# A change to a kernel

A Trainium2 kernel in raw Bass. Each change is traced through the code before it is run; then its result is given, and at the end why.

## The inputs

From the reference program:

~~~python
kernel_name = 'mk_gnn_ffn_d1_gnn_r8_44c1ef'
~~~

The reference program's inputs, by name, type and shape:

~~~text
x: float32 [6250, 256]
src: int32 [100000]
dst: int32 [100000]
edge_attr_64: float32 [100000, 64]
L0_gnn_W: float32 [256, 256]
L0_gnn_A: float32 [1, 576]
L0_ffn_Wr: float32 [256, 8]
L0_ffn_br: float32 [8]
L0_ffn_W1: float32 [8, 256, 256]
L0_ffn_b1: float32 [8, 256]
L0_ffn_g1: float32 [8, 256]
L0_ffn_be1: float32 [8, 256]
L0_ffn_m1: float32 [8, 256]
L0_ffn_v1: float32 [8, 256]
L0_ffn_W2: float32 [8, 256, 256]
L0_ffn_b2: float32 [8, 256]
L0_ffn_g2: float32 [8, 256]
L0_ffn_be2: float32 [8, 256]
L0_ffn_m2: float32 [8, 256]
L0_ffn_v2: float32 [8, 256]
L0_ffn_Wo: float32 [8, 256, 256]
L0_ffn_bo: float32 [8, 256]
~~~

## The kernel

This version passes the check below. Parts that the changes do not touch are left out, as marked.

~~~python
from contextlib import ExitStack
import concourse.bass as bass
from concourse import mybir
F32 = mybir.dt.float32
F32R = mybir.dt.float32r
BF16 = mybir.dt.bfloat16
I32 = mybir.dt.int32
U32 = mybir.dt.uint32
ALU = mybir.AluOpType
ACT = mybir.ActivationFunctionType
AX = mybir.AxisListType
NODES, EDGES, F, EDIM, EXPERTS = 6250, 100000, 256, 64, 8
NB = 125
NB_HALF = (NB + 1) // 2
BLOCKS = NODES // NB
GROUPS = BLOCKS // 2
TILES = 17
CAP = TILES * 128
ROW = F + 2
KC = F // 128
SPAN = 32
ROWS_D = EDGES // SPAN
PS = 125
CB = 5
CHUNKS = BLOCKS // CB
ALPHA, LN_EPS, BN_EPS = 0.2, 1e-5, 1e-3
FAR = 1e30
HI, LO = 0, 1
STAGED = 6
PRODUCTS = ((HI, HI), (HI, LO), (LO, HI))
NT_ROUNDS = [(0, 6), (6, 12), (12, 17)]
SLOTS = 24
FRAMES = 3
BLOCK_STEPS = {
# ... lines 35 to 38 left out
GROUP_STEPS = {
# ... lines 40 to 42 left out
AGG_PARTS = [(0, 6), (6, 12), (12, 17)]
FIRST_LAYER = {1: 32, 2: 36, 3: 40}
def timetable():
    steps, layers = {}, {}
    for name, slot in BLOCK_STEPS.items():
        for q in range(2):
            steps.setdefault(slot + q * (SLOTS // 2), []).append((name, q))
    for name, slot in GROUP_STEPS.items():
        steps.setdefault(slot, []).append((name, 0))
    for layer, slot in FIRST_LAYER.items():
        for e in range(EXPERTS):
            layers[slot + 3 * e] = (layer, e)
    return steps, layers
STEPS, LAYERS = timetable()
def gnn_ffn_program(nc, x, src, dst, edge_attr, gnn_W, gnn_A, Wr, br, W1, b1, g1, be1, m1, v1,
                    W2, b2, g2, be2, m2, v2, Wo, bo, out):
    table = nc.dram_tensor("table", (NODES, ROW), F32, kind="Internal").ap()
    dst_rows = dst.rearrange("(r s) -> r s", s=SPAN)
    x_blocks = x.rearrange("(b p) f -> p b f", p=NB)
    table_blocks = table.rearrange("(b p) f -> p b f", p=NB)
    with ExitStack() as ctx:
        def sb(name, shape, dt=F32):
            return ctx.enter_context(nc.sbuf_tensor(name, shape, dt))
        def sem(name):
            return ctx.enter_context(nc.semaphore(name))
        def pair(name):
            return [sem(f"{name}{q}") for q in range(2)]
        def bank(name, dt=F32):
            return ctx.enter_context(nc.psum_tensor(name, [128, 2048 // (2 if dt == BF16 else 4)], dt))
        w1 = sb("w1", [128, 2, EXPERTS * KC, F], F32R)
        w2 = sb("w2", [128, 2, EXPERTS * KC, F], F32R)
        wo = sb("wo", [128, 2, EXPERTS * KC, F], F32R)
        gwT = sb("gwT", [128, KC, F])
        a_cols = sb("a_cols", [128, 2 * KC])
        a_e = sb("a_e", [128, EDIM])
        wr = sb("wr", [128, KC, EXPERTS])
        br_row = sb("br_row", [1, EXPERTS])
        bo_sb = sb("bo_sb", [EXPERTS, F])
        bn_cols = sb("bn_cols", [128, 4, EXPERTS * KC])
        ident = sb("ident", [128, 128])
        ident_b = sb("ident_b", [128, 128], BF16)
        ones = sb("ones", [128, 128])
        eps_ln = sb("eps_ln", [128, 1])
# ... lines 86 to 94 left out
        start_col = sb("start_col", [BLOCKS, 1])
        starts = sb("starts", [1, BLOCKS], I32)
        mv = sb("mv", [NB, 2, CB, 2])
        std = sb("std", [NB, 2, CB])
        rstd = sb("rstd", [NB, 2, CB])
        nmr = sb("nmr", [NB, 2, CB])
        dots = sb("dots", [NB, 2, 2, CB])
        sdst = sb("sdst", [NB, BLOCKS])
        sdst_r = sb("sdst_r", [NB, BLOCKS])
        sdst3 = sb("sdst3", [NB, BLOCKS, 3], BF16)
        node_ids = sb("node_ids", [128, NB, TILES], BF16)
        block_base = sb("block_base", [128, 2])
        two_blocks = sb("two_blocks", [128, 1])
        dst_l = sb("dst_l", [128, TILES], BF16)
        src_t = sb("src_t", [128, 2, TILES], I32)
        dst_t = sb("dst_t", [128, 2, TILES], I32)
        attr = sb("attr", [128, 2, TILES, EDIM])
        rows = sb("rows", [128, 2, TILES, ROW])
        early = rows.rearrange("p q j f -> p (q j f)")
        XC, TR = 2 * CB * F, 2 * CB * ROW
        xc = early[0:NB, 0:XC].rearrange("p (q b f) -> p q b f", q=2, b=CB)
        tr = early[0:NB, XC:XC + TR].rearrange("p (q b f) -> p q b f", q=2, b=CB)
        s_edge = sb("s_edge", [128, TILES])
        t_edge = sb("t_edge", [128, 2, TILES])
        other = sb("other", [128, 2, NB, TILES], BF16)
        masked = sb("masked", [128, NB_HALF, TILES])
        colmax = sb("colmax", [128, NB])
        mine_T = sb("mine_T", [NB, TILES, 128], BF16)
# ... lines 123 to 136 left out
        xn = sb("xn", [NB, 2, F])
# ... lines 138 to 147 left out
        h1 = sb("h1", [128, 2, 2, KC, 2 * NB], F32R)
        h2 = sb("h2", [128, 2, 2, KC, 2 * NB], F32R)
        h_mem = sb("h_mem", [128, 2, 512])
        h_full = h_mem[:, :, 0:KC * 2 * NB].rearrange("p l (c n) -> p l c n", c=KC)
        acc = sb("acc", [NB, 2, F])
        gw = h_mem[:, 0, :].rearrange("p (c f) -> p c f", c=KC)
        a_wide = h_mem[:, 1, :].rearrange("p (k n) -> p k n", k=2 * KC)
        junk = xn
        w_staged = early[:, XC + TR:XC + TR + STAGED * KC * F].rearrange("p (n c f) -> p n c f", n=STAGED, c=KC)
        ids_i = early[:, XC + TR:XC + TR + NB * TILES].bitcast(I32)
        R = EXPERTS * KC
        wgt_mem = wgt.rearrange("p j n -> p (j n)")
        bn = wgt_mem[0:R, 0:16 * 128].rearrange("p (k n) -> p k n", n=128)
        bn_in, bn_tmp, bn_rows = bn[:, 0:10], bn[:, 10:12], bn[:, 12:16]
        st6 = wgt_mem[0:NB, 16 * 128:16 * 128 + 12 * CB].rearrange("p (q b k) -> p q b k", q=2, k=6)
        masked_mem = masked.rearrange("p n j -> p (n j)")
        SAMPLES = EDGES // PS // SPAN
        HALF = BLOCKS * SAMPLES // 2
        below = masked_mem[0:PS, 0:HALF].bitcast(BF16).rearrange("p (b n) -> p b n", b=BLOCKS)
        window = masked_mem[0:BLOCKS, HALF:HALF + SPAN].bitcast(I32)
        in_row = masked_mem[0:BLOCKS, HALF + SPAN:HALF + 2 * SPAN]
        dst_all = mine_T.rearrange("p j e -> p (j e)")[0:PS, 0:2 * EDGES // PS].bitcast(I32)
        u_rows = acc
        p_agg = bank("p_agg")
        p_nt = [bank("p_nt0", BF16), bank("p_nt1", BF16)]
        p_att = bank("p_att")
        p_mix = bank("p_mix")
        p_l1 = bank("p_l1")
        p_l2 = bank("p_l2")
        p_l3 = bank("p_l3")
        l_gnn = sem("l_gnn")
        l_dst = sem("l_dst")
        l_bn = sem("l_bn")
        l_small = sem("l_small")
        l_w = sem("l_w")
        w_hi_ready = sem("w_hi_ready")
        w_split = sem("w_split")
        l_x = pair("l_x")
        consts_ready = sem("consts_ready")
        gwT_done = sem("gwT_done")
        awide_ready = sem("awide_ready")
        u_done = sem("u_done")
        gw_copied = sem("gw_copied")
        counts_ready = sem("counts_ready")
        counts_summed = sem("counts_summed")
        row_ready = sem("row_ready")
        window_loaded = sem("window_loaded")
# ... lines 195 to 199 left out
        bn_turned = sem("bn_turned")
        bn_cols_ready = sem("bn_cols_ready")
        stats_ready = sem("stats_ready")
        std_ready = sem("std_ready")
        rstd_ready = sem("rstd_ready")
        table_rows = sem("table_rows")
        table_dots = sem("table_dots")
        table_stored = pair("table_stored")
        edges_loaded = pair("edges_loaded")
        x_loaded = pair("x_loaded")
        products_ready = pair("products_ready")
        gathered = pair("gathered")
        other_ready = pair("other_ready")
        nt_done = sem("nt_done")
# ... lines 214 to 253 left out
        out_stored = sem("out_stored")
        def wait(eng, semaphore, value):
            if not isinstance(value, int) or value > 0:
                eng.wait_ge(semaphore, value)
        def over_groups(eng, attention, experts, behind=0):
            def frame(i, ages):
                for s in range(SLOTS):
                    for age in ages:
                        if s + age * SLOTS - behind in LAYERS:
                            experts(i - age, *LAYERS[s + age * SLOTS - behind])
                    for age in ages:
                        for what, q in STEPS.get(s + age * SLOTS, []):
                            attention(i - age, what, q)
# ... lines 267 to 272 left out
        block = ctx.enter_context(nc.Block())
        @block.sync
        def _(sp):
            sp.dma_start(gw, gnn_W.rearrange("(c p) f -> p c f", p=128)).then_inc(l_gnn, 16)
            sp.dma_start(a_cols[:], gnn_A[0, 0:2 * F].rearrange("(c p) -> p c", p=128), allow_slow_non_contiguous=True).then_inc(l_gnn, 16)
            sp.dma_start(a_e[:], gnn_A[0:1, 2 * F:2 * F + EDIM].broadcast_to([128, EDIM])).then_inc(l_gnn, 16)
            sp.dma_start(xc[:, 0], x_blocks[:, 0:CB, :]).then_inc(l_x[0], 16)
            sp.dma_start(dst_all, dst.rearrange("(p n) -> p n", p=PS)).then_inc(l_dst, 16)
            sp.dma_start(xc[:, 1], x_blocks[:, CB:2 * CB, :]).then_inc(l_x[1], 16)
            for n, a in enumerate((b1, g1, be1, m1, v1, b2, g2, be2, m2, v2)):
                sp.dma_start(bn_in[:, n, :], a.rearrange("e (c p) -> (e c) p", p=128)).then_inc(l_bn, 16)
            sp.dma_start(wr[:], Wr.rearrange("(c p) e -> p c e", p=128)).then_inc(l_small, 16)
            sp.dma_start(br_row[:], br.rearrange("(o e) -> o e", o=1)).then_inc(l_small, 16)
            sp.dma_start(bo_sb[:], bo).then_inc(l_small, 16)
            def store_rows(c, q, last=False):
                sp.wait_ge(table_dots, c + 1)
                sp.dma_start(table_blocks[:, bass.ds(c * CB, CB), :], tr[:, q]).then_inc(table_stored[q], 16)
                if not last:
                    sp.dma_start(xc[:, q], x_blocks[:, bass.ds(c * CB + 2 * CB, CB), :]).then_inc(l_x[q], 16)
            sp.wait_ge(consts_ready, 1)
            with sp.Fori(0, CHUNKS // 2 - 1) as i:
                sp.wait_ge(w_split, i * STAGED)
                for n in range(STAGED):
                    w, k = (W1, W2, Wo)[n % 3], n // 3
                    sp.dma_start(w_staged[:, n], w[bass.ds(i * 2 + k, 1)].rearrange("e (c p) f -> p (e c) f", p=128)).then_inc(l_w, 16)
                for q in range(2):
                    store_rows(i * 2 + q, q)
            for q in range(2):
                store_rows(CHUNKS - 2 + q, q, last=True)
            sp.wait_ge(starts_ready, 1)
            def load_edges(i, q):
                first = sp.value_load(starts[0:1, bass.ds(i * 2 + q, 1)], min_val=0, max_val=EDGES - CAP)
                for t, of in ((src_t, src), (dst_t, dst)):
                    sp.dma_start(t[:, q, :], of[bass.ds(first, CAP)].rearrange("(p j) -> p j", j=TILES)).then_inc(edges_loaded[q], 16)
                sp.dma_start(attr[:, q], edge_attr[bass.ds(first, CAP), :].rearrange("(p j) d -> p j d", j=TILES)).then_inc(edges_loaded[q], 16)
            def load_x(i, q):
                sp.dma_start(x1[:, q, :], x[bass.ds(i * (2 * NB) + q * NB, NB), :]).then_inc(x_loaded[q], 16)
            def store_out(g):
                sp.wait_ge(y_added, g * EXPERTS + EXPERTS + 1)
                sp.dma_start(out[bass.ds(g * (2 * NB), 2 * NB), :].rearrange("(q p) f -> p q f", p=NB), acc[:]).then_inc(out_stored, 16)
            def next_edges(i):
                for q in range(2):
                    sp.wait_ge(gathered[q], i * (16 * TILES))
                    sp.wait_ge(other_ready[q], i)
                    load_edges(i, q)
            def next_x(i):
                sp.wait_ge(base_ready, i)
                for q in range(2):
                    load_x(i, q)
# ... lines 322 to 332 left out
            for g in range(GROUPS - 3, GROUPS):
                store_out(g)
            sp.wait_ge(out_stored, 16 * (GROUPS + 1))
        @block.gpsimd
        def _(pool):
# ... lines 338 to 353 left out
            pool.drain()
            nc.gpsimd.tensor_copy(ident_b[:], ident[:]).then_inc(consts_ready, 1)
            def split_weights(i):
                for n in range(STAGED):
                    pool.wait_ge(l_w, i * (16 * STAGED) + 16 * STAGED)
                    w, k = (w1, w2, wo)[n % 3], n // 3
                    e = bass.ds(i * (2 * KC) + k * KC, KC)
                    nc.gpsimd.tensor_copy(w[:, HI, e], w_staged[:, n]).then_inc(w_hi_ready, 1)
                    pool.wait_ge(w_hi_ready, i * STAGED + n + 1)
                    nc.gpsimd.tensor_tensor(w[:, LO, e], w_staged[:, n], w[:, HI, e].bitcast(F32), ALU.subtract).then_inc(w_split, 1)
            pool.wait_ge(row_ready, 1)
            nc.gpsimd.indirect_dma_start(window, None, dst_rows, bass.IndirectOffsetOnAxis(ap=row_i[:].bitcast(U32), axis=0)).then_inc(window_loaded, 16)
            with pool.Fori(0, EXPERTS // 2) as i:
                split_weights(i)
            pool.wait_ge(w_split, 3 * EXPERTS)
            for q in range(2):
                pool.wait_ge(table_stored[q], 16 * (CHUNKS // 2))
            def gather(i, q):
                wait(pool, other_ready[q], i)
                pool.wait_ge(edges_loaded[q], i * 48 + 48)
                nc.gpsimd.tensor_tensor(block_base[:, q:q + 1], block_base[:, q:q + 1], two_blocks[:], ALU.add)
                wait(pool, agg_done, i * 2 + q - 1)
                nc.gpsimd.tensor_tensor(attr[:, q], attr[:, q], a_e[:].unsqueeze(1).broadcast_to([128, TILES, EDIM]),
                                        ALU.mult).then_inc(products_ready[q], 1)
                for j in range(TILES):
                    nc.gpsimd.indirect_dma_start(
                        rows[:, q, j, :], None, table,
                        bass.IndirectOffsetOnAxis(ap=src_t[:, q, j:j + 1].bitcast(U32), axis=0)).then_inc(gathered[q], 16)
            for q in range(2):
                gather(0, q)
            with pool.Fori(1, GROUPS) as i:
                for q in range(2):
                    gather(i, q)
        @block.scalar
        def _(act):
            act.nop().then_inc(h1_ready, 1)
            act.nop().then_inc(h2_ready, 1)
            act.nop().then_inc(out_stored, 16)
            act.wait_ge(consts_ready, 1)
            act.wait_ge(l_bn, 160)
            for l in range(2):
                last = nc.scalar.activation(bn_tmp[:, l, :], bn_in[:, 5 * l + 4, :], ACT.Sqrt, bias=eps_bn[0:EXPERTS * KC, :])
            last.then_inc(bn_var_ready, 1)
            def table_chunk(c, q):
                act.wait_ge(stats_ready, c + 1)
                nc.scalar.activation(std[:, q, :], mv[:, q, :, 1], ACT.Sqrt, bias=eps_ln[0:NB, :]).then_inc(std_ready, 1)
                act.wait_ge(rstd_ready, c + 1)
                wait(act, table_stored[q], (c - q) * 8)
                for b in range(CB):
                    last = nc.scalar.activation(tr[:, q, b, 0:F], xc[:, q, b, :], ACT.Identity,
                                                bias=nmr[:, q, b:b + 1], scale=rstd[:, q, b:b + 1])
                last.then_inc(table_rows, 1)
            for q in range(2):
                table_chunk(q, q)
            with act.Fori(1, CHUNKS // 2) as i:
                for q in range(2):
                    table_chunk(i * 2 + q, q)
            def attention(i, what, q):
                b = i * 2 + q
                if what in ("nt0", "nt1", "nt2"):
                    r = int(what[2])
                    lo, hi = NT_ROUNDS[r]
                    act.wait_ge(nt_done, b * 3 + r + 1)
                    if r == 0:
                        wait(act, spread_done, b)
                    nc.scalar.activation(mine_T[:, lo:hi, :].rearrange("p j e -> p (j e)"),
                                         p_nt[(r) % 2][0:NB, 0:(hi - lo) * 128], ACT.Copy, bias=1.0, scale=-1.0).then_inc(mine_ready, 1)
                elif what == "exp":
                    act.wait_ge(score_ready, b + 1)
                    wait(act, wgt_ready, b)
                    nc.scalar.activation(ex[:], score[:], ACT.Exp).then_inc(exp_ready, 1)
                elif what == "scale":
                    act.wait_ge(den_ready, b + 1)
                    wait(act, agg_turned, b)
                    nc.scalar.activation(agg, p_agg[0:NB, 0:F], ACT.Copy, scale=den[:, 1:2]).then_inc(agg_ready, 1)
                elif what == "turned":
                    act.wait_ge(agg_turned, b + 1)
                    nc.scalar.activation(aggT.rearrange("p c n -> p (c n)"), p_mix[:, 0:KC * NB], ACT.Copy).then_inc(aggT_ready, 1)
                elif what == "std":
                    act.wait_ge(moments_ready, i + 1)
                    nc.scalar.activation(lnstd[:], lnmv[:, :, 1], ACT.Sqrt, bias=eps_ln[0:NB, :]).then_inc(lnstd_ready, 1)
                elif what == "x_hi":
                    act.wait_ge(x_turned, i + 1)
                    nc.scalar.activation(xT[:, HI].rearrange("p c n -> p (c n)"), p_mix[:, 0:KC * 2 * NB], ACT.Copy).then_inc(xT_hi_ready, 1)
                elif what == "route_exp":
                    act.wait_ge(negmax_ready, i + 1)
                    for z in range(2):
                        last = nc.scalar.activation(r_exp[:, z, :], p_mix[0:NB, z * EXPERTS:(z + 1) * EXPERTS], ACT.Exp,
                                                    bias=r_negmax[:, z:z + 1], accum_out=r_sum[:, z:z + 1])
                    last.then_inc(r_exp_ready, 1)
                elif what == "turned_w":
                    act.wait_ge(w_turned, i + 1)
                    nc.scalar.activation(r_wT, p_mix[0:EXPERTS, 0:2 * NB], ACT.Copy).then_inc(wT_ready, 1)
            def experts(g, layer, e):
                n = g * EXPERTS + e
                if layer == 3:
                    return
                done, bank_, h, full, hi_ready, lo_ready = ((l1_done, p_l1, h1, h1_full, h1_hi_ready, h1_ready),
                                                            (l2_done, p_l2, h2, h2_full, h2_hi_ready, h2_ready))[layer - 1]
                act.wait_ge(lo_ready, n + 1)
                act.wait_ge(done, n + 1)
                for m in range(KC):
                    k = e * KC + m
                    last = nc.scalar.activation(h_full[:, layer - 1, m, :], bank_[:, m * 2 * NB:(m + 1) * 2 * NB], ACT.Relu,
                                                bias=bn_cols[:, 2 * layer - 1, k:k + 1], scale=bn_cols[:, 2 * layer - 2, k:k + 1])
                last.then_inc(full, 1)
                act.wait_ge(full, n + 1)
                nc.scalar.activation(h[:, e % 2, HI], h_full[:, layer - 1], ACT.Copy).then_inc(hi_ready, 1)
            act.wait_ge(bn_cols_ready, 1)
            over_groups(act, attention, experts)
        @block.vector
        def _(v):
            V = nc.vector
            v.nop().then_inc(y_added, 1)
            V.memset(tr[:, :, :, F:F + 1], 1.0)
            v.wait_ge(l_gnn, 48)
            V.tensor_copy(a_wide, a_cols[:].unsqueeze(2).broadcast_to([128, 2 * KC, 128])).then_inc(awide_ready, 1)
            def stats(c, q):
                v.wait_ge(l_x[q], (c - q) * 8 + 16)
                for b in range(CB):
                    V.bn_stats(st6[:, q, b, :], xc[:, q, b, :])
                v.drain()
                for b in range(CB):
                    last = V.bn_aggr(mv[:, q, b, :], st6[:, q, b, :])
                last.then_inc(stats_ready, 1)
            def scale(c, q):
                v.wait_ge(std_ready, c + 1)
                V.reciprocal(rstd[:, q, :], std[:, q, :])
                v.drain()
                V.scalar_tensor_tensor(out=nmr[:, q, :], in0=mv[:, q, :, 0], scalar=-1.0, in1=rstd[:, q, :],
                                       op0=ALU.mult, op1=ALU.mult).then_inc(rstd_ready, 1)
            def dot_rows(c, q):
                v.wait_ge(table_rows, c + 1)
                for b in range(CB):
                    V.tensor_tensor_reduce(junk[:, 0, :], tr[:, q, b, 0:F], u_rows[:, 0, :], 1.0, 0.0, ALU.mult, ALU.add,
                                           dots[:, q, 0, b:b + 1])
                    V.tensor_tensor_reduce(junk[:, 1, :], tr[:, q, b, 0:F], u_rows[:, 1, :], 1.0, 0.0, ALU.mult, ALU.add,
                                           dots[:, q, 1, b:b + 1])
                    v.drain()
                V.tensor_copy(tr[:, q, :, F + 1], dots[:, q, 0, :]).then_inc(table_dots, 1)
                V.tensor_copy(sdst[:, bass.ds(c * CB, CB)], dots[:, q, 1, :])
            stats(0, 0)
            v.wait_ge(l_dst, 16)
            v.wait_ge(consts_ready, 1)
            V.tensor_tensor(below, dst_all.rearrange("p (n s) -> p n s", s=SPAN)[:, :, 0].unsqueeze(1).broadcast_to([PS, BLOCKS, SAMPLES]),
                            bound_row[0:PS, :].unsqueeze(2).broadcast_to([PS, BLOCKS, SAMPLES]), ALU.is_lt)
            v.drain()
            V.tensor_reduce(below_n[:], below, AX.X, ALU.add).then_inc(counts_ready, 1)
            v.wait_ge(gwT_done, 1)
            V.tensor_copy(gwT.rearrange("p c f -> p (c f)"), p_l1[:, :]).then_inc(gw_copied, 1)
            v.wait_ge(u_done, 1)
            V.tensor_copy(u_rows.rearrange("p s f -> p (s f)"), p_l2[0:NB, :])
            v.wait_ge(counts_summed, 1)
            V.tensor_scalar(row_f[:], p_att[0:BLOCKS, 0:1], -1.0, 0.0, ALU.add, ALU.max)
            v.drain()
            V.tensor_copy(row_i[:], row_f[:]).then_inc(row_ready, 1)
            scale(0, 0)
            stats(1, 1)
            v.wait_ge(window_loaded, 16)
            V.tensor_scalar(in_row, window, bound_col[:, 0:1], None, ALU.is_lt)
            v.drain()
            V.tensor_reduce(in_row_n[:], in_row, AX.X, ALU.add)
            v.drain()
            V.scalar_tensor_tensor(out=start_col[:], in0=row_f[:], scalar=float(SPAN), in1=in_row_n[:], op0=ALU.mult, op1=ALU.add)
            v.drain()
# ... lines 519 to 528 left out
                last = V.tensor_tensor(bn_rows[:, 2 * l + 1, :], bn_rows[:, 2 * l + 1, :], bn_in[:, 5 * l + 2, :], ALU.add)
            last.then_inc(bn_rows_ready, 1)
            v.wait_ge(start_turned, 1)
            V.tensor_copy(starts[:], p_att[0:1, 64:64 + BLOCKS]).then_inc(starts_ready, 1)
            v.wait_ge(bn_turned, 1)
            V.tensor_copy(bn_cols.rearrange("p n k -> p (n k)"), p_l3[:, 0:4 * EXPERTS * KC]).then_inc(bn_cols_ready, 1)
            dot_rows(0, 0)
            with v.Fori(0, CHUNKS // 2 - 1) as i:
                for q in (1, 0):
                    c = i * 2 + (1 if q else 2)
                    scale(c, q)
                    stats(c + 1, 1 - q)
                    dot_rows(c, q)
            scale(CHUNKS - 1, 1)
            dot_rows(CHUNKS - 1, 1)
            v.drain()
            V.tensor_copy(sdst3[:, :, 0], sdst[:])
            v.drain()
            V.tensor_tensor(sdst_r[:], sdst[:], sdst3[:, :, 0], ALU.subtract)
            v.drain()
            V.tensor_copy(sdst3[:, :, 1], sdst_r[:])
# ... lines 550 to 553 left out
            def greatest(q, lo, hi):
                V.scalar_tensor_tensor(out=masked[:, 0:hi - lo], in0=other[:, q, lo:hi], scalar=-FAR,
                                       in1=t_edge[:, q, :].unsqueeze(1).broadcast_to([128, hi - lo, TILES]), op0=ALU.mult, op1=ALU.add)
                v.drain()
                return V.tensor_reduce(colmax[:, lo:hi], masked[:, 0:hi - lo], AX.X, ALU.max)
            def attention(i, what, q):
                b = i * 2 + q
                if what == "edges":
# ... lines 562 to 564 left out
                    v.drain()
                    wait(v, nt_done, (b - 1) * 3)
                    V.tensor_tensor(other[:, q], dst_l[:].unsqueeze(1).broadcast_to([128, NB, TILES]), node_ids[:],
                                    ALU.not_equal).then_inc(other_ready[q], 1)
# ... lines 569 to 641 left out
                elif what == "route_max":
                    v.wait_ge(routed, i + 1)
                    V.tensor_reduce(r_negmax[:], p_mix[0:NB, 0:2 * EXPERTS].rearrange("p (q e) -> p q e", q=2), AX.X, ALU.max,
                                    negate=True).then_inc(negmax_ready, 1)
                elif what == "gates":
                    v.wait_ge(r_exp_ready, i + 1)
# ... lines 648 to 652 left out
                elif what == "base":
                    v.wait_ge(bias_done, i + 1)
                    V.tensor_tensor(base[:], p_mix[0:NB, :].rearrange("p (q f) -> p q f", q=2), x1[:], ALU.add).then_inc(base_ready, 1)
            def experts(g, layer, e):
                n = g * EXPERTS + e
# ... lines 658 to 673 left out
        def _(pe):
            T = nc.tensor
            pe.wait_ge(consts_ready, 1)
            pe.wait_ge(l_gnn, 48)
            for k in range(KC):
                for c in range(KC):
                    o = (k * KC + c) * 128
                    last = T.transpose(p_l1[:, o:o + 128], gw[:, c, k * 128:(k + 1) * 128], ident[:])
            last.then_inc(gwT_done, 1)
            pe.wait_ge(awide_ready, 1)
            for s in range(2):
                for c in range(KC):
                    last = T.matmul(p_l2[:, s * F:(s + 1) * F], a_wide[:, s * KC + c, :], gw[:, c, :],
                                    start=(c == 0), stop=(c == KC - 1))
            last.then_inc(u_done, 1)
            pe.wait_ge(counts_ready, 1)
            T.matmul(p_att[0:BLOCKS, 0:1], below_n[:], ones[0:PS, 0:1], start=True, stop=True).then_inc(counts_summed, 1)
            pe.wait_ge(start_ready, 1)
            T.matmul(p_att[0:1, 64:64 + BLOCKS], start_col[:], ident[0:BLOCKS, 0:BLOCKS], start=True, stop=True).then_inc(start_turned, 1)
            pe.wait_ge(bn_rows_ready, 1)
            for n in range(4):
                last = T.transpose(p_l3[:, n * R:(n + 1) * R], bn_rows[:, n, :], ident[0:R, 0:R])
            last.then_inc(bn_turned, 1)
            pe.wait_ge(gw_copied, 1)
            pe.wait_ge(starts_ready, 1)
            pe.wait_ge(bn_cols_ready, 1)
            pe.wait_ge(l_small, 48)
            def attention(i, what, q):
                b = i * 2 + q
                if what in ("nt0", "nt1", "nt2"):
                    r = int(what[2])
                    lo, hi = NT_ROUNDS[r]
                    if r == 0:
                        pe.wait_ge(other_ready[q], i + 1)
                        wait(pe, mine_ready, b * 3)
                    if r == 2:
                        pe.wait_ge(mine_ready, b * 3 + 1)
# ... lines 711 to 713 left out
                elif what == "colmax":
                    pe.wait_ge(colmax_ready, b + 1)
                    wait(pe, score_ready, b)
                    T.transpose(p_att[0:NB, 0:128], colmax[:], ident[:]).then_inc(colmax_turned, 1)
                elif what == "spread":
                    pe.wait_ge(mine_ready, b * 3 + 3)
# ... lines 720 to 730 left out
                elif what == "turn":
                    pe.wait_ge(agg_ready, b + 1)
                    if q == 0:
                        wait(pe, base_ready, i)
                    else:
                        pe.wait_ge(x1_ready, b)
# ... lines 737 to 804 left out
_INS = ['x', 'src', 'dst', 'edge_attr_64', 'L0_gnn_W', 'L0_gnn_A', 'L0_ffn_Wr', 'L0_ffn_br', 'L0_ffn_W1', 'L0_ffn_b1',
        'L0_ffn_g1', 'L0_ffn_be1', 'L0_ffn_m1', 'L0_ffn_v1', 'L0_ffn_W2', 'L0_ffn_b2', 'L0_ffn_g2', 'L0_ffn_be2',
        'L0_ffn_m2', 'L0_ffn_v2', 'L0_ffn_Wo', 'L0_ffn_bo']
def kernel(**inputs):
# ... lines 809 to 813 left out
    for name in _INS:
        a = _np.ascontiguousarray(inputs[name])
        arrays[f"in_{name}_dram"] = a
        args.append(nc.dram_tensor(f"in_{name}_dram", a.shape, mybir.dt.from_np(a.dtype), kind="ExternalInput").ap())
    out = nc.dram_tensor("out_dram", (NODES, F), F32, kind="ExternalOutput").ap()
# ... lines 819 to 822 left out
~~~

## The check

Each version is built for the chip and then run in the instruction-level simulator with its race detector on. The run must end, and the outputs must be finite and agree with the reference within bounds. A version can fail by a data race, a semaphore race, a deadlock, NaN or inf, wrong values, a read of memory that it has not written, or a refusal by the build. The simulator fills memory that was never written with NaN and refuses most reads of bytes that still belong to an earlier tile. The race detector takes semaphore waits and drains, with what follows from them, as order. Queue order serves between TensorE's matmuls and transposes, except in the row-tile case below; on another engine it does not order a compute instruction's write after an earlier compute instruction's read, whatever the distance. It also counts as data races, when nothing orders them, two engines on one PSUM bank and 32-partition quadrant, reads included; two matmuls from different row tiles of one tiling mode into one bank and quadrant; and two Pool instructions in which different Q7 cores both read or both write the same 16 partitions, the cores being counted from each operand's start partition. A wait on an engine's compute instruction covers its earlier compute instructions. Most reads of SBUF or PSUM bytes last written under another tensor's name are refused, padding included.

## Change 1, to the kernel above

~~~diff
--- before.py
+++ after.py
@@ -23,6 +23,8 @@
 PS = 125
 CB = 5
 CHUNKS = BLOCKS // CB
+CHUNK_BUFS = 4
+EVEN_BLOCKS, ODD_BLOCKS = range(0, CB, 2), range(1, CB, 2)
 ALPHA, LN_EPS, BN_EPS = 0.2, 1e-5, 1e-3
 FAR = 1e30
 HI, LO = 0, 1
@@ -74,6 +76,7 @@
         wo = sb("wo", [128, 2, EXPERTS * KC, F], F32R)
         gwT = sb("gwT", [128, KC, F])
         a_cols = sb("a_cols", [128, 2 * KC])
+        u_cols = sb("u_cols", [128, KC, 2])
         a_e = sb("a_e", [128, EDIM])
         wr = sb("wr", [128, KC, EXPERTS])
         br_row = sb("br_row", [1, EXPERTS])
@@ -98,7 +101,6 @@
         std = sb("std", [NB, 2, CB])
         rstd = sb("rstd", [NB, 2, CB])
         nmr = sb("nmr", [NB, 2, CB])
-        dots = sb("dots", [NB, 2, 2, CB])
         sdst = sb("sdst", [NB, BLOCKS])
         sdst_r = sb("sdst_r", [NB, BLOCKS])
         sdst3 = sb("sdst3", [NB, BLOCKS, 3], BF16)
@@ -111,9 +113,8 @@
         attr = sb("attr", [128, 2, TILES, EDIM])
         rows = sb("rows", [128, 2, TILES, ROW])
         early = rows.rearrange("p q j f -> p (q j f)")
-        XC, TR = 2 * CB * F, 2 * CB * ROW
-        xc = early[0:NB, 0:XC].rearrange("p (q b f) -> p q b f", q=2, b=CB)
-        tr = early[0:NB, XC:XC + TR].rearrange("p (q b f) -> p q b f", q=2, b=CB)
+        TR = CHUNK_BUFS * CB * ROW
+        tr = early[0:NB, 0:TR].rearrange("p (q b f) -> p q b f", q=CHUNK_BUFS, b=CB)
         s_edge = sb("s_edge", [128, TILES])
         t_edge = sb("t_edge", [128, 2, TILES])
         other = sb("other", [128, 2, NB, TILES], BF16)
@@ -151,10 +152,9 @@
         h_full = h_mem[:, :, 0:KC * 2 * NB].rearrange("p l (c n) -> p l c n", c=KC)
         acc = sb("acc", [NB, 2, F])
         gw = h_mem[:, 0, :].rearrange("p (c f) -> p c f", c=KC)
-        a_wide = h_mem[:, 1, :].rearrange("p (k n) -> p k n", k=2 * KC)
-        junk = xn
-        w_staged = early[:, XC + TR:XC + TR + STAGED * KC * F].rearrange("p (n c f) -> p n c f", n=STAGED, c=KC)
-        ids_i = early[:, XC + TR:XC + TR + NB * TILES].bitcast(I32)
+        hT = h_mem[:, 1, 0:KC * 2 * NB].rearrange("p (z m) -> p z m", z=2)
+        w_staged = early[:, TR:TR + STAGED * KC * F].rearrange("p (n c f) -> p n c f", n=STAGED, c=KC)
+        ids_i = early[:, TR:TR + NB * TILES].bitcast(I32)
         R = EXPERTS * KC
         wgt_mem = wgt.rearrange("p j n -> p (j n)")
         bn = wgt_mem[0:R, 0:16 * 128].rearrange("p (k n) -> p k n", n=128)
@@ -167,7 +167,6 @@
         window = masked_mem[0:BLOCKS, HALF:HALF + SPAN].bitcast(I32)
         in_row = masked_mem[0:BLOCKS, HALF + SPAN:HALF + 2 * SPAN]
         dst_all = mine_T.rearrange("p j e -> p (j e)")[0:PS, 0:2 * EDGES // PS].bitcast(I32)
-        u_rows = acc
         p_agg = bank("p_agg")
         p_nt = [bank("p_nt0", BF16), bank("p_nt1", BF16)]
         p_att = bank("p_att")
@@ -175,6 +174,7 @@
         p_l1 = bank("p_l1")
         p_l2 = bank("p_l2")
         p_l3 = bank("p_l3")
+        p_dots = [p_l1, p_l2]
         l_gnn = sem("l_gnn")
         l_dst = sem("l_dst")
         l_bn = sem("l_bn")
@@ -182,10 +182,10 @@
         l_w = sem("l_w")
         w_hi_ready = sem("w_hi_ready")
         w_split = sem("w_split")
-        l_x = pair("l_x")
+        l_x = [sem(f"l_x{k}") for k in range(CHUNK_BUFS)]
         consts_ready = sem("consts_ready")
         gwT_done = sem("gwT_done")
-        awide_ready = sem("awide_ready")
+        u_copied = sem("u_copied")
         u_done = sem("u_done")
         gw_copied = sem("gw_copied")
         counts_ready = sem("counts_ready")
@@ -203,8 +203,12 @@
         std_ready = sem("std_ready")
         rstd_ready = sem("rstd_ready")
         table_rows = sem("table_rows")
-        table_dots = sem("table_dots")
-        table_stored = pair("table_stored")
+        h_turned = sem("h_turned")
+        hT_ready = pair("hT_ready")
+        dotted = sem("dotted")
+        dots_read = sem("dots_read")
+        row_complete = sem("row_complete")
+        table_stored = sem("table_stored")
         edges_loaded = pair("edges_loaded")
         x_loaded = pair("x_loaded")
         products_ready = pair("products_ready")
@@ -276,29 +280,30 @@
             sp.dma_start(gw, gnn_W.rearrange("(c p) f -> p c f", p=128)).then_inc(l_gnn, 16)
             sp.dma_start(a_cols[:], gnn_A[0, 0:2 * F].rearrange("(c p) -> p c", p=128), allow_slow_non_contiguous=True).then_inc(l_gnn, 16)
             sp.dma_start(a_e[:], gnn_A[0:1, 2 * F:2 * F + EDIM].broadcast_to([128, EDIM])).then_inc(l_gnn, 16)
-            sp.dma_start(xc[:, 0], x_blocks[:, 0:CB, :]).then_inc(l_x[0], 16)
+            def load_chunk(c):
+                sp.dma_start(tr[:, c % CHUNK_BUFS, :, 0:F], x_blocks[:, c * CB:(c + 1) * CB, :]).then_inc(l_x[c % CHUNK_BUFS], 16)
+            load_chunk(0)
             sp.dma_start(dst_all, dst.rearrange("(p n) -> p n", p=PS)).then_inc(l_dst, 16)
-            sp.dma_start(xc[:, 1], x_blocks[:, CB:2 * CB, :]).then_inc(l_x[1], 16)
+            load_chunk(1)
+            load_chunk(2)
             for n, a in enumerate((b1, g1, be1, m1, v1, b2, g2, be2, m2, v2)):
                 sp.dma_start(bn_in[:, n, :], a.rearrange("e (c p) -> (e c) p", p=128)).then_inc(l_bn, 16)
             sp.dma_start(wr[:], Wr.rearrange("(c p) e -> p c e", p=128)).then_inc(l_small, 16)
             sp.dma_start(br_row[:], br.rearrange("(o e) -> o e", o=1)).then_inc(l_small, 16)
             sp.dma_start(bo_sb[:], bo).then_inc(l_small, 16)
-            def store_rows(c, q, last=False):
-                sp.wait_ge(table_dots, c + 1)
-                sp.dma_start(table_blocks[:, bass.ds(c * CB, CB), :], tr[:, q]).then_inc(table_stored[q], 16)
-                if not last:
-                    sp.dma_start(xc[:, q], x_blocks[:, bass.ds(c * CB + 2 * CB, CB), :]).then_inc(l_x[q], 16)
             sp.wait_ge(consts_ready, 1)
-            with sp.Fori(0, CHUNKS // 2 - 1) as i:
-                sp.wait_ge(w_split, i * STAGED)
-                for n in range(STAGED):
-                    w, k = (W1, W2, Wo)[n % 3], n // 3
-                    sp.dma_start(w_staged[:, n], w[bass.ds(i * 2 + k, 1)].rearrange("e (c p) f -> p (e c) f", p=128)).then_inc(l_w, 16)
-                for q in range(2):
-                    store_rows(i * 2 + q, q)
-            for q in range(2):
-                store_rows(CHUNKS - 2 + q, q, last=True)
+            load_chunk(3)
+            for c in range(CHUNKS):
+                if c < EXPERTS // 2:
+                    wait(sp, w_split, c * STAGED)
+                    for n in range(STAGED):
+                        w, k = (W1, W2, Wo)[n % 3], n // 3
+                        sp.dma_start(w_staged[:, n], w[c * 2 + k].rearrange("(c p) f -> p c f", p=128)).then_inc(l_w, 16)
+                sp.wait_ge(row_complete, c + 1)
+                sp.dma_start(table_blocks[:, c * CB:(c + 1) * CB, :], tr[:, c % CHUNK_BUFS]).then_inc(table_stored, 16)
+                if CHUNK_BUFS <= c + 3 < CHUNKS:
+                    sp.wait_ge(table_stored, 16 * c)
+                    load_chunk(c + 3)
             sp.wait_ge(starts_ready, 1)
             def load_edges(i, q):
                 first = sp.value_load(starts[0:1, bass.ds(i * 2 + q, 1)], min_val=0, max_val=EDGES - CAP)
@@ -366,8 +371,7 @@
             with pool.Fori(0, EXPERTS // 2) as i:
                 split_weights(i)
             pool.wait_ge(w_split, 3 * EXPERTS)
-            for q in range(2):
-                pool.wait_ge(table_stored[q], 16 * (CHUNKS // 2))
+            pool.wait_ge(table_stored, 16 * CHUNKS)
             def gather(i, q):
                 wait(pool, other_ready[q], i)
                 pool.wait_ge(edges_loaded[q], i * 48 + 48)
@@ -389,25 +393,39 @@
             act.nop().then_inc(h1_ready, 1)
             act.nop().then_inc(h2_ready, 1)
             act.nop().then_inc(out_stored, 16)
+            act.nop().then_inc(hT_ready[1], 1)
             act.wait_ge(consts_ready, 1)
             act.wait_ge(l_bn, 160)
             for l in range(2):
                 last = nc.scalar.activation(bn_tmp[:, l, :], bn_in[:, 5 * l + 4, :], ACT.Sqrt, bias=eps_bn[0:EXPERTS * KC, :])
             last.then_inc(bn_var_ready, 1)
-            def table_chunk(c, q):
+            def deviations(c, k):
                 act.wait_ge(stats_ready, c + 1)
-                nc.scalar.activation(std[:, q, :], mv[:, q, :, 1], ACT.Sqrt, bias=eps_ln[0:NB, :]).then_inc(std_ready, 1)
+                nc.scalar.activation(std[:, k % 2, :], mv[:, k % 2, :, 1], ACT.Sqrt, bias=eps_ln[0:NB, :]).then_inc(std_ready, 1)
+            def normalise_rows(c, k):
                 act.wait_ge(rstd_ready, c + 1)
-                wait(act, table_stored[q], (c - q) * 8)
                 for b in range(CB):
-                    last = nc.scalar.activation(tr[:, q, b, 0:F], xc[:, q, b, :], ACT.Identity,
-                                                bias=nmr[:, q, b:b + 1], scale=rstd[:, q, b:b + 1])
-                last.then_inc(table_rows, 1)
-            for q in range(2):
-                table_chunk(q, q)
-            with act.Fori(1, CHUNKS // 2) as i:
-                for q in range(2):
-                    table_chunk(i * 2 + q, q)
+                    nc.scalar.activation(tr[:, k, b, 0:F], tr[:, k, b, 0:F], ACT.Identity,
+                                         bias=nmr[:, k % 2, b:b + 1], scale=rstd[:, k % 2, b:b + 1]).then_inc(table_rows, 1)
+            def copy_turned_rows(c):
+                for n, b in enumerate(ODD_BLOCKS):
+                    act.wait_ge(h_turned, c * CB + b + 1)
+                    act.wait_ge(dotted, c * CB + max(b - 1, 0) + 1)
+                    nc.scalar.activation(hT[:, 1], p_agg[:, 0:KC * NB], ACT.Copy).then_inc(hT_ready[1], 1)
+            def over_chunks(c, k):
+                if not isinstance(c, int) or c + 1 < CHUNKS:
+                    normalise_rows(c + 1, (k + 1) % CHUNK_BUFS)
+                copy_turned_rows(c)
+                if not isinstance(c, int) or c + 2 < CHUNKS:
+                    deviations(c + 2, (k + 2) % CHUNK_BUFS)
+            deviations(0, 0)
+            normalise_rows(0, 0)
+            deviations(1, 1)
+            with act.Fori(0, CHUNKS // CHUNK_BUFS) as i:
+                for k in range(CHUNK_BUFS):
+                    over_chunks(i * CHUNK_BUFS + k, k)
+            for c in range(CHUNKS // CHUNK_BUFS * CHUNK_BUFS, CHUNKS):
+                over_chunks(c, c % CHUNK_BUFS)
             def attention(i, what, q):
                 b = i * 2 + q
                 if what in ("nt0", "nt1", "nt2"):
@@ -466,32 +484,39 @@
             V = nc.vector
             v.nop().then_inc(y_added, 1)
             V.memset(tr[:, :, :, F:F + 1], 1.0)
-            v.wait_ge(l_gnn, 48)
-            V.tensor_copy(a_wide, a_cols[:].unsqueeze(2).broadcast_to([128, 2 * KC, 128])).then_inc(awide_ready, 1)
-            def stats(c, q):
-                v.wait_ge(l_x[q], (c - q) * 8 + 16)
+            v.nop().then_inc(hT_ready[0], 1)
+            def stats(c, k):
+                v.wait_ge(l_x[k], (c - k) * (16 // CHUNK_BUFS) + 16)
                 for b in range(CB):
-                    V.bn_stats(st6[:, q, b, :], xc[:, q, b, :])
+                    V.bn_stats(st6[:, k % 2, b, :], tr[:, k, b, 0:F])
                 v.drain()
                 for b in range(CB):
-                    last = V.bn_aggr(mv[:, q, b, :], st6[:, q, b, :])
+                    last = V.bn_aggr(mv[:, k % 2, b, :], st6[:, k % 2, b, :])
                 last.then_inc(stats_ready, 1)
-            def scale(c, q):
+            def scale(c, k):
                 v.wait_ge(std_ready, c + 1)
-                V.reciprocal(rstd[:, q, :], std[:, q, :])
+                V.reciprocal(rstd[:, k % 2, :], std[:, k % 2, :])
                 v.drain()
-                V.scalar_tensor_tensor(out=nmr[:, q, :], in0=mv[:, q, :, 0], scalar=-1.0, in1=rstd[:, q, :],
+                V.scalar_tensor_tensor(out=nmr[:, k % 2, :], in0=mv[:, k % 2, :, 0], scalar=-1.0, in1=rstd[:, k % 2, :],
                                        op0=ALU.mult, op1=ALU.mult).then_inc(rstd_ready, 1)
-            def dot_rows(c, q):
-                v.wait_ge(table_rows, c + 1)
-                for b in range(CB):
-                    V.tensor_tensor_reduce(junk[:, 0, :], tr[:, q, b, 0:F], u_rows[:, 0, :], 1.0, 0.0, ALU.mult, ALU.add,
-                                           dots[:, q, 0, b:b + 1])
-                    V.tensor_tensor_reduce(junk[:, 1, :], tr[:, q, b, 0:F], u_rows[:, 1, :], 1.0, 0.0, ALU.mult, ALU.add,
-                                           dots[:, q, 1, b:b + 1])
-                    v.drain()
-                V.tensor_copy(tr[:, q, :, F + 1], dots[:, q, 0, :]).then_inc(table_dots, 1)
-                V.tensor_copy(sdst[:, bass.ds(c * CB, CB)], dots[:, q, 1, :])
+            def copy_turned_rows(c):
+                for b in EVEN_BLOCKS:
+                    v.wait_ge(h_turned, c * CB + b + 1)
+                    v.wait_ge(dotted, c * CB + max(b - 1, 0) + 1)
+                    V.tensor_copy(hT[:, 0], p_mix[:, 0:KC * NB]).then_inc(hT_ready[0], 1)
+            def complete_rows(c, k):
+                v.wait_ge(dotted, c * CB + CB + 1)
+                dots = p_dots[k % 2][0:NB, 0:2 * CB].rearrange("p (b s) -> p b s", s=2)
+                V.tensor_copy(tr[:, k, :, F + 1], dots[:, :, 0]).then_inc(row_complete, 1)
+                V.tensor_copy(sdst[:, bass.ds(c * CB, CB)], dots[:, :, 1]).then_inc(dots_read, 1)
+            def over_chunks(c, k):
+                more = not isinstance(c, int) or c + 2 < CHUNKS
+                if more:
+                    stats(c + 2, (k + 2) % CHUNK_BUFS)
+                copy_turned_rows(c)
+                complete_rows(c, k)
+                if more:
+                    scale(c + 2, (k + 2) % CHUNK_BUFS)
             stats(0, 0)
             v.wait_ge(l_dst, 16)
             v.wait_ge(consts_ready, 1)
@@ -502,13 +527,14 @@
             v.wait_ge(gwT_done, 1)
             V.tensor_copy(gwT.rearrange("p c f -> p (c f)"), p_l1[:, :]).then_inc(gw_copied, 1)
             v.wait_ge(u_done, 1)
-            V.tensor_copy(u_rows.rearrange("p s f -> p (s f)"), p_l2[0:NB, :])
+            V.tensor_copy(u_cols.rearrange("p c s -> p (c s)"), p_l2[:, 0:2 * KC]).then_inc(u_copied, 1)
             v.wait_ge(counts_summed, 1)
             V.tensor_scalar(row_f[:], p_att[0:BLOCKS, 0:1], -1.0, 0.0, ALU.add, ALU.max)
             v.drain()
             V.tensor_copy(row_i[:], row_f[:]).then_inc(row_ready, 1)
             scale(0, 0)
             stats(1, 1)
+            scale(1, 1)
             v.wait_ge(window_loaded, 16)
             V.tensor_scalar(in_row, window, bound_col[:, 0:1], None, ALU.is_lt)
             v.drain()
@@ -532,15 +558,11 @@
             V.tensor_copy(starts[:], p_att[0:1, 64:64 + BLOCKS]).then_inc(starts_ready, 1)
             v.wait_ge(bn_turned, 1)
             V.tensor_copy(bn_cols.rearrange("p n k -> p (n k)"), p_l3[:, 0:4 * EXPERTS * KC]).then_inc(bn_cols_ready, 1)
-            dot_rows(0, 0)
-            with v.Fori(0, CHUNKS // 2 - 1) as i:
-                for q in (1, 0):
-                    c = i * 2 + (1 if q else 2)
-                    scale(c, q)
-                    stats(c + 1, 1 - q)
-                    dot_rows(c, q)
-            scale(CHUNKS - 1, 1)
-            dot_rows(CHUNKS - 1, 1)
+            with v.Fori(0, CHUNKS // CHUNK_BUFS) as i:
+                for k in range(CHUNK_BUFS):
+                    over_chunks(i * CHUNK_BUFS + k, k)
+            for c in range(CHUNKS // CHUNK_BUFS * CHUNK_BUFS, CHUNKS):
+                over_chunks(c, c % CHUNK_BUFS)
             v.drain()
             V.tensor_copy(sdst3[:, :, 0], sdst[:])
             v.drain()
@@ -680,11 +702,11 @@
                     o = (k * KC + c) * 128
                     last = T.transpose(p_l1[:, o:o + 128], gw[:, c, k * 128:(k + 1) * 128], ident[:])
             last.then_inc(gwT_done, 1)
-            pe.wait_ge(awide_ready, 1)
-            for s in range(2):
-                for c in range(KC):
-                    last = T.matmul(p_l2[:, s * F:(s + 1) * F], a_wide[:, s * KC + c, :], gw[:, c, :],
-                                    start=(c == 0), stop=(c == KC - 1))
+            for k in range(KC):
+                for n in range(2):
+                    for c in range(KC):
+                        last = T.matmul(p_l2[:, k * 2 + n:k * 2 + n + 1], gw[:, c, k * 128:(k + 1) * 128], a_cols[:, n * KC + c:n * KC + c + 1],
+                                        start=(c == 0), stop=(c == KC - 1))
             last.then_inc(u_done, 1)
             pe.wait_ge(counts_ready, 1)
             T.matmul(p_att[0:BLOCKS, 0:1], below_n[:], ones[0:PS, 0:1], start=True, stop=True).then_inc(counts_summed, 1)
@@ -695,9 +717,37 @@
                 last = T.transpose(p_l3[:, n * R:(n + 1) * R], bn_rows[:, n, :], ident[0:R, 0:R])
             last.then_inc(bn_turned, 1)
             pe.wait_ge(gw_copied, 1)
+            pe.wait_ge(u_copied, 1)
             pe.wait_ge(starts_ready, 1)
             pe.wait_ge(bn_cols_ready, 1)
             pe.wait_ge(l_small, 48)
+            pe.nop().then_inc(dotted, 1)
+            pe.nop().then_inc(dots_read, 2)
+            def over_chunks(c, k):
+                def turn_row(b):
+                    pe.wait_ge(table_rows, c * CB + b + 1)
+                    pe.wait_ge(hT_ready[b % 2], c * len((EVEN_BLOCKS, ODD_BLOCKS)[b % 2]) + b // 2 + 1)
+                    for f in range(KC):
+                        last = T.transpose((p_mix, p_agg)[b % 2][:, f * NB:(f + 1) * NB], tr[:, k, b, f * 128:(f + 1) * 128], ident[0:NB, 0:NB])
+                    last.then_inc(h_turned, 1)
+                def dot_row(b):
+                    pe.wait_ge(hT_ready[b % 2], c * len((EVEN_BLOCKS, ODD_BLOCKS)[b % 2]) + b // 2 + 2)
+                    if b == 0:
+                        pe.wait_ge(dots_read, c + 1)
+                    for f in range(KC):
+                        last = T.matmul(p_dots[k % 2][0:NB, 2 * b:2 * b + 2], hT[:, b % 2, f * NB:(f + 1) * NB], u_cols[:, f, :],
+                                        start=(f == 0), stop=(f == KC - 1))
+                    last.then_inc(dotted, 1)
+                turn_row(0)
+                for b in range(1, CB):
+                    turn_row(b)
+                    dot_row(b - 1)
+                dot_row(CB - 1)
+            with pe.Fori(0, CHUNKS // CHUNK_BUFS) as i:
+                for k in range(CHUNK_BUFS):
+                    over_chunks(i * CHUNK_BUFS + k, k)
+            for c in range(CHUNKS // CHUNK_BUFS * CHUNK_BUFS, CHUNKS):
+                over_chunks(c, c % CHUNK_BUFS)
             def attention(i, what, q):
                 b = i * 2 + q
                 if what in ("nt0", "nt1", "nt2"):
~~~

### Trace

1. The hunks in order.
- Constants: CHUNK_BUFS=4; EVEN_BLOCKS 0,2,4; ODD_BLOCKS 1,3.
- SBUF: `u_cols` is added, `dots` goes; `xc` merges into a four-slot `tr`; `hT` replaces `a_wide` in `h_mem`; `w_staged` and `ids_i` move.
- `u_rows` and `junk` go; `p_dots` names p_l1 and p_l2.
- Semaphores: four `l_x`; `u_copied`, `h_turned`, `hT_ready`, `dotted`, `dots_read`, `row_complete`; one `table_stored` instead of a pair.
- SP: unrolled loads and stores. Pool: one final table wait.
- ACT: in-place normalisation and odd hT copies. DVE: statistics, even hT copies, dot results.
- PE: u as columns, then transposes and dot matmuls per row.

2. Sizes. `rows` has 2·17·258 = 8772 floats per partition. TR = 4·5·258 = 5160; with staging 6·2·256 = 3072 the end is 8232, and with ids 5160+2125 = 7285. Both fit. hT uses 500 of 512 floats of `h_mem[:, 1]`; gw lies in `h_mem[:, 0]`. `dots` freed 80 bytes and `u_cols` takes 16.

3. Are the u columns the same numbers? For k, n, the matmul contracts `gw[:, c, k*128:(k+1)*128]` with a_cols column n·2+c over c, giving u[k·128+m] in column 2k+n. `u_cols` reads p_l2 columns 0..3 as (c s), so s=0 is still the `F + 1` column and s=1 still feeds sdst. a_cols and gw come under `l_gnn` 48, which PE waits for. DVE copies after `u_done`, and PE waits `u_copied` before p_l2 is reused. The values agree.

4. Statistics. CHUNKS=10, so loops cover chunks 0..7 and Python covers 8 and 9. `(c - k) * (16 // CHUNK_BUFS) + 16` gives 16 for c=0..3, 32 for 4..7, 48 for 8 and 9, matching one load per slot use. Can `mv[k % 2]` be overwritten early? stats(2) follows scale(0), which waited `std_ready` 1, so ACT has read it; DVE's own read in scale(0) is separated by the drain inside stats. `std` is rewritten by deviations(c+2) after ACT waited `rstd_ready` c+1. `rstd` and `nmr` are rewritten by scale(c+2) after complete_rows(c), whose `dotted` value follows all five `table_rows` of c. st6 reuse has intervening drains.

5. In-place rows. ACT writes `tr[:, k, b, 0:F]` over itself after `rstd_ready`, which follows DVE's bn_stats reads. PE waits `table_rows` 5c+b+1 before each transpose. Column F is set once by the DVE memset, disjoint from loads, and precedes `row_complete`. Column F+1 comes before the store through that semaphore.

6. Turned rows. hT_ready[0] starts at 1 by a DVE nop, hT_ready[1] at 1 by an ACT nop. For c=0: turn 0 needs even 1, turn 1 odd 1, dot 0 even 2, turn 2 even 2, dot 1 odd 2, turn 3 odd 2, turn 4 even 3, dot 4 even 4. For c=1, turn 0 needs 4, already reached; c=9 ends at even 31 = 1+30. Copies: b=2 waits dotted 5c+2, which is row 0's dot with the initial nop; b=3 waits 5c+3, row 1's dot; b=1 waits 5c+1, past the preceding row 3. hT is free on each rewrite, and no cycle appears in PE's order turn 0, turn 1, dot 0, turn 2.

7. Banks. p_mix goes between PE and DVE, p_agg between PE and ACT, each handed over by `h_turned` and `hT_ready`. `dots_read` starts at 2; chunk 2 waits 3, so chunk 0's reads of p_l1 are done, and chunk 9 waits 10, chunk 7's read of p_l2. Each start=True group closes before the next; the Trainium skill says first_mm clears bits, not data, so earlier dot columns survive. p_l1 is free through `gw_copied`. Later attention and expert code is partly left out and is not guessed at.

8. Progress of SP. The weights for c=1 wait `w_split` 6 and for c=3, 18; Pool's split for each i consumes that load. Chunk 4's load is issued at c=1 after `row_complete` 2, and DVE needs it in over_chunks(2), which comes after. No circular wait is found.

9. What does `sp.wait_ge(table_stored, 16 * c)` prove? Lines: the store `.then_inc(table_stored, 16)` of chunk c is issued first, then the wait for 16·c, then `load_chunk(c + 3)` into slot (c−1)%4. Trip c=1: store 0 was issued at c=0 with no wait after it; store 1 is issued after `row_complete` 2, a DVE signal that depends on no store. Two DMAs are now in flight on one semaphore, with 32 increments to come, and the wait asks for 16. A mixture of the two stores' increments can meet it while store 0 still reads slot 0. The load of chunk 4, into slot 0, is then issued.

10. Does something else order store 0 before store 1? Both leave SP's queue, but the Trainium skill's DMA page states completion is not FIFO per issuing engine, and that two DMAs in flight sharing one semaphore let the later one's early increments fill the earlier one's count; it asks for one semaphore per in-flight slot. Between the stores SP waits only on `w_split` and `row_complete`; Pool's split and DVE's rows do not wait on `table_stored`. Nothing closes it.

11. Trip c=2: store 2 is issued, wait 32; store 1 or store 2 can supply the second sixteen. Trip c=6: stores 5 and 6 against 96. It recurs on all six loads. In the old version, parity semaphores plus ACT's `wait(act, table_stored[q], (c - q) * 8)` kept one store per semaphore in flight when waited; both went. Pool's final 160 counts all ten stores and is sound.

12. Weighing. Slots, counts, banks and aliasing elsewhere close on printed lines. The open fault is the shared `table_stored`: a wait that increments of different stores can meet, first at c=1. The ambiguous wait is the root. The forecast is a semaphore race; the remaining doubt is whether the checker counts two stores of one queue as ordered.

Verdict before the run: it fails with a semaphore race (chance of passing: 17 in 100).

### Result

The version failed with a semaphore race.

~~~text
SemaphoreRace: SP (I-92) waits for semaphore $137 table_stored >= 16, which can be met by SP (I-81) (incremented it to 16) and also by SP (I-90) (incremented it to 32): on hardware the wait may pass after either.
~~~

## Trying a fix

Steps 9 to 11 found this. The wait for `table_stored >= 16` in I-92 is trip c=1's; I-81 is store 0 and I-90 store 1. The repair needs one semaphore per `tr` slot, each counted by its own stores, in SP's wait and Pool's.

~~~diff
--- before.py
+++ after.py
@@ -209,5 +209,5 @@
         dots_read = sem("dots_read")
         row_complete = sem("row_complete")
-        table_stored = sem("table_stored")
+        table_stored = [sem(f"table_stored{k}") for k in range(CHUNK_BUFS)]
         edges_loaded = pair("edges_loaded")
         x_loaded = pair("x_loaded")
@@ -301,7 +301,7 @@
                         sp.dma_start(w_staged[:, n], w[c * 2 + k].rearrange("(c p) f -> p c f", p=128)).then_inc(l_w, 16)
                 sp.wait_ge(row_complete, c + 1)
-                sp.dma_start(table_blocks[:, c * CB:(c + 1) * CB, :], tr[:, c % CHUNK_BUFS]).then_inc(table_stored, 16)
+                sp.dma_start(table_blocks[:, c * CB:(c + 1) * CB, :], tr[:, c % CHUNK_BUFS]).then_inc(table_stored[c % CHUNK_BUFS], 16)
                 if CHUNK_BUFS <= c + 3 < CHUNKS:
-                    sp.wait_ge(table_stored, 16 * c)
+                    sp.wait_ge(table_stored[(c + 3) % CHUNK_BUFS], (c + 3) // CHUNK_BUFS * 16)
                     load_chunk(c + 3)
             sp.wait_ge(starts_ready, 1)
@@ -372,5 +372,6 @@
                 split_weights(i)
             pool.wait_ge(w_split, 3 * EXPERTS)
-            pool.wait_ge(table_stored, 16 * CHUNKS)
+            for k in range(CHUNK_BUFS):
+                pool.wait_ge(table_stored[k], 16 * len(range(k, CHUNKS, CHUNK_BUFS)))
             def gather(i, q):
                 wait(pool, other_ready[q], i)
~~~

Trips c=1 to 4 wait for 16 on slots 0 to 3, and c=5 and 6 for 32 on slots 0 and 1, so each wait names store c-1. A slot's next store follows its reload, hence that wait. Pool counts 48, 48, 32 and 32, all ten stores. Three semaphores are added, and $137 leaves likely room under 256. The main risk is a second fault in the hT or bank hand-over; recounting found none. Chance of passing: 86 in 100.

The patched version passed the check.

The run confirms that one semaphore per `tr` slot removes the ambiguous wait, and the check reports no second fault; the patched version was not run on a chip. The patch cures the fault. Each wait still names the store of chunk c-1, as the change intended, so no overlap is given up; the cost is three more semaphores. The edits passed together, and none was tested alone. The sentence that the repair needs one semaphore per `tr` slot asks for too much: by the printed lines two semaphores, by the parity of c, would also do, since the wait in trip c names store c-1 and store c+1, the next of that parity, is issued only after it.

## Why change 1 failed

A wait for a count proves one DMA finished only if no other DMA in flight can supply that count. The rule comes from the message, and the Trainium skill's DMA page agrees. Before the change, parity semaphores and ACT's wait before rewriting `tr[:, q]` kept one store in flight on each.

On a chip the early pass is possible too (not run).

The trace in hindsight. Steps 9 and 10 decided it: store 1 issued before the wait for 16, no wait on store 0 between them, and the skill page's warning on shared semaphores. Recounted, the six loads (c=1 to 6), the wait of 32 at c=2, 96 at c=6 and Pool's 160 all hold, as do the 8232 floats of `rows` and the `hT_ready` value 31.

The result settles step 12's remaining doubt for this wait: the checker does not count the increments of these two stores, on one queue and one semaphore, as ordered. The patched version supports the closures of steps 2 to 8, since the lines they rest on, apart from the store's semaphore, are unchanged there. Step 7 left later bank use to left-out lines, and said so.

To carry over. When a change merges per-slot DMA semaphores into one, or issues the next DMA before waiting for the previous one, count the DMAs in flight at each wait: if a later one's increments can supply the awaited value, the wait does not prove that the earlier one finished.
